# A change to a kernel

A Trainium2 kernel in raw Bass for eight cores. Each change is traced through the code before it is run; then its result is given, and at the end why.

## The inputs

From the reference program:

~~~python
kernel_name = 'mk_seq_postln_d1_jaxref_r8_890d24'
_drawn_inputs = setup_inputs
def setup_inputs(seed: int=0):
    np.random.seed(seed)
    _w = jnp.asarray
    def _L0_attn_setup():
        import jax, jax.numpy as jnp
        import numpy as np
        B, S, HID = (2, 256, 256)
        NH, D_NOPE, D_ROPE, D_Q, D_V, LORA = (16, 128, 64, 192, 128, 64)
        SCALE = D_Q ** (-0.5)
        EPS = 1e-06
        def _rms_norm(x, weight, eps=EPS):
            xf = x.astype(jnp.float32)
            var = jnp.mean(xf * xf, axis=-1, keepdims=True)
            return (weight * (xf * jax.lax.rsqrt(var + eps))).astype(x.dtype)
        def _rotate_half(x):
            half = x.shape[-1] // 2
            return jnp.concatenate([-x[..., half:], x[..., :half]], axis=-1)
        key = jax.random.key(seed)
        ks = jax.random.split(key, 5)
        return {'hidden_states': jax.random.normal(ks[0], (B, S, HID), dtype=jnp.float32), 'Wq': jax.random.normal(ks[1], (NH * D_Q, HID), dtype=jnp.float32) * 0.02, 'Wkva': jax.random.normal(ks[2], (LORA + D_ROPE, HID), dtype=jnp.float32) * 0.02, 'kv_a_norm_weight': jnp.ones((LORA,), dtype=jnp.float32), 'Wkvb': jax.random.normal(ks[3], (NH * (D_NOPE + D_V), LORA), dtype=jnp.float32) * 0.02, 'Wo': jax.random.normal(ks[4], (HID, NH * D_V), dtype=jnp.float32) * 0.02, 'cos': jnp.ones((1, D_ROPE), dtype=jnp.float32), 'sin': jnp.zeros((1, D_ROPE), dtype=jnp.float32)}
    _L0_attn_in = _L0_attn_setup()
    def _L0_ffn_setup():
        import jax, jax.numpy as jnp
        import numpy as np
        DIM_IN = 256
        DIM_HIDDEN = 1024
        key = jax.random.key(seed)
        k_x, k_g, k_u, k_d = jax.random.split(key, 4)
        s_in = 1.0 / np.sqrt(DIM_IN)
        s_hid = 1.0 / np.sqrt(DIM_HIDDEN)
        x = jax.random.normal(k_x, (4, 256, DIM_IN), dtype=jnp.float32)
        w_gate = jax.random.uniform(k_g, (DIM_HIDDEN, DIM_IN), jnp.float32, -s_in, s_in)
        w_up = jax.random.uniform(k_u, (DIM_HIDDEN, DIM_IN), jnp.float32, -s_in, s_in)
        w_down = jax.random.uniform(k_d, (DIM_IN, DIM_HIDDEN), jnp.float32, -s_hid, s_hid)
        return {'x': x, 'w_gate': w_gate, 'w_up': w_up, 'w_down': w_down}
    _L0_ffn_in = _L0_ffn_setup()
    _d = {'L0_attn_hidden_states': _L0_attn_in['hidden_states'], 'L0_attn_Wq': _L0_attn_in['Wq'], 'L0_attn_Wkva': _L0_attn_in['Wkva'], 'L0_attn_kv_a_norm_weight': _L0_attn_in['kv_a_norm_weight'], 'L0_attn_Wkvb': _L0_attn_in['Wkvb'], 'L0_attn_Wo': _L0_attn_in['Wo'], 'L0_attn_cos': _L0_attn_in['cos'], 'L0_attn_sin': _L0_attn_in['sin'], 'L0_ffn_w_gate': _L0_ffn_in['w_gate'], 'L0_ffn_w_up': _L0_ffn_in['w_up'], 'L0_ffn_w_down': _L0_ffn_in['w_down']}
    _x0 = _d['L0_attn_hidden_states']
    _d['L0_attn_hidden_states'] = jax.random.normal(jax.random.fold_in(jax.random.key(seed), 1), (8, 256, 256), dtype=_x0.dtype)
    del _x0
    return _d
def setup_inputs(seed=0):
    import zlib
    import numpy as np
    out = dict(_drawn_inputs(seed))
    spreads = {'L0_attn_kv_a_norm_weight': (1.0, 0.6),
     'L0_attn_cos': (1.0, 0.6),
     'L0_attn_sin': (0.0, 0.8)}
    factors = {'L0_attn_Wq': 8.0}
    for name, (base, spread) in spreads.items():
        noise = np.random.default_rng([zlib.crc32(name.encode()), seed]).standard_normal(out[name].shape)
        drawn = base * np.exp(spread * noise) if base else spread * noise
        out[name] = jnp.asarray(drawn.astype(out[name].dtype))
    for name, factor in factors.items():
        out[name] = (out[name] * factor).astype(out[name].dtype)
    return out
~~~

## The kernel

This version passes the check below.

~~~python
from contextlib import ExitStack
import numpy as np
import concourse.bass as bass
from concourse import mybir
from concourse.alu_op_type import AluOpType as ALU
F32 = mybir.dt.float32
F32R = mybir.dt.float32r
ACT = mybir.ActivationFunctionType
N_CORES = 8
P = 128
S, HID = 256, 256
NH, NOPE, ROPE, DV, LORA = 16, 128, 64, 128, 64
DQ = NOPE + ROPE
FF = 1024
NT = S // P
NC = HID // P
NP = NH // 2
NJ = FF // P
NL = 4
ND = 2
WF = 2 * 2 * NC * P
A_SLOTS, B_SLOTS, F_SLOTS = 4, 3, 3
PROJECTED = {NP - 2: [0], NP - 1: [1, 2, 3]}
SPLIT_IN = [[], [0], [1], [2], [3], [4], [], []]
FIRST_POOL = 5
SCALE = float(DQ) ** -0.5
RMS_EPS = 1e-6
LN_EPS = 1e-5
MASKED = -3.0e38
TOP = 3.4e38
CAUSAL = 3 * P
WA_K, WA_PE, WA = 2 * HID, 2 * HID + 2 * LORA, 2 * HID + 2 * LORA + NC * 2 * ROPE
HALF = ROPE // 2
AT_SIN, AT_NORM, LINE = ROPE, 2 * ROPE, 2 * ROPE + LORA
ROW_SAME, ROW_SWAP, ROW = LORA, LORA + ROPE, LORA + 2 * ROPE
WB_O, WB = 2 * LORA, 2 * LORA + 2 * HID
def layer(nc, xt_in, wkva, line_in, wa, wb, wff, out):
    with ExitStack() as ctx:
        def sb(name, shape, dt=F32):
            return ctx.enter_context(nc.sbuf_tensor(name, shape, dt))
        def pb(name, shape):
            return ctx.enter_context(nc.psum_tensor(name, shape, F32))
        def sem(name):
            return ctx.enter_context(nc.semaphore(name))
        warm = sb("warm", [P, S], F32R)
        ident = sb("ident", [P, P])
        mask = sb("mask", [P, 2 * P])
        ones = sb("ones", [P, P])
        line = sb("line", [1, LINE])
        row = sb("row", [P, ROW])
        cs_sq = sb("cs_sq", [1, 2 * ROPE])
        cs_prod = sb("cs_prod", [1, ROPE])
        spread = sb("spread", [P, ROW])
        k_raw, k_swap = (sb(n, [P, NT, ROPE]) for n in ("k_raw", "k_swap"))
        mhalf = sb("mhalf", [P, 2])
        wkvat = sb("wkvat", [P, NC, P])
        wa_raw = sb("wa_raw", [P, A_SLOTS, WA])
        wb_raw = sb("wb_raw", [P, B_SLOTS, WB])
        ff_raw = sb("ff_raw", [P, F_SLOTS, WF])
        a_hi, a_lo = (sb(f"a_{n}", [P, NC, NH, P], F32R) for n in ("hi", "lo"))
        b_hi, b_lo = (sb(f"b_{n}", [P, NP, HID], F32R) for n in ("hi", "lo"))
        ff_hi, ff_lo = (sb(f"ff_{n}", [P, NL + ND, WF], F32R) for n in ("hi", "lo"))
        xt = sb("xt", [P, NC, S])
        xt_hi, xt_lo = (sb(f"xt_{n}", [P, NC, S], F32R) for n in ("hi", "lo"))
        ckv = sb("ckv", [P, NT, P])
        squares = sb("squares", [P, NT, LORA])
        ssq, msq, rms = (sb(n, [P, NT]) for n in ("ssq", "msq", "rms"))
        kt = sb("kt", [P, P])
        kt_hi, kt_lo = (sb(f"kt_{n}", [P, S], F32R) for n in ("hi", "lo"))
        q0 = sb("q0", [P, 2, 2, P])
        q1_hi, q1_lo = (sb(f"q1_{n}", [P, 2, 2, P], F32R) for n in ("hi", "lo"))
        prob = sb("prob", [P, 2, 2, CAUSAL])
        nmax, rowsum, rrow = (sb(n, [P, 2, 2, NT]) for n in ("nmax", "rowsum", "rrow"))
        pt = sb("pt", [P, 2, CAUSAL])
        o_hi, o_lo = (sb(f"o_{n}", [P, NP, S], F32R) for n in ("hi", "lo"))
        res = sb("res", [P, NT, HID])
        stats = sb("stats", [P, NT, 6])
        moments = sb("moments", [P, NT, 2])
        vareps, rstd = sb("vareps", [P, NT]), sb("rstd", [P, NT])
        x1, y = sb("x1", [P, NT, HID]), sb("y", [P, NT, HID])
        x1t_hi, x1t_lo = (sb(f"x1t_{n}", [P, NC, S], F32R) for n in ("hi", "lo"))
        act_g = sb("act_g", [P, 2, S])
        h_sum = sb("h_sum", [P, 2, S])
        h_hi, h_lo = o_hi, o_lo
        q_ps = pb("q_ps", [P, 2, S])
        s_ps = [pb(f"s_ps{h}", [P, 512]) for h in range(2)]
        t_ps = [pb(f"t_ps{h}", [P, 512]) for h in range(2)]
        o_ps = pb("o_ps", [P, 2, S])
        o_bank = o_ps[:, :, :].rearrange("p h s -> p (h s)")
        early_q_ps = o_ps
        a_ps = pb("a_ps", [P, 512])
        b_ps = pb("b_ps", [P, 512])
        ckv_ps, kt_ps, spread_ps = t_ps[1], t_ps[0], b_ps
        out_ps = [a_ps, q_ps[:, :, :].rearrange("p h s -> p (h s)")]
        x1t_ps = t_ps
        gu_ps = [s_ps[0], s_ps[1], t_ps[0], t_ps[1]]
        dn_ps = [o_bank, b_ps]
        line_loaded, xt_loaded, wkva_loaded = (sem(f"{n}_loaded") for n in ("line", "xt", "wkva"))
        wa_loaded = [sem(f"wa{s}_loaded") for s in range(NP)]
        wb_loaded = [sem(f"wb{s}_loaded") for s in range(NP)]
        ff_loaded = [sem(f"ff{i}_loaded") for i in range(NL + ND)]
        stored = sem("stored")
        zeroed, ident_ready, mask_ready, mhalf_ready, warm_ready = (
            sem(f"{n}") for n in ("zeroed", "ident_ready", "mask_ready", "mhalf_ready", "warm_ready"))
        row_products, row_ready, spread_done, spread_ready, k_swapped = (
            sem(n) for n in ("row_products", "row_ready", "spread_done", "spread_ready", "k_swapped"))
        ckv_done, ckv_ready, ssq_ready, msq_ready, rms_ready, c_ready = (
            sem(n) for n in ("ckv_done", "ckv_ready", "ssq_ready", "msq_ready", "rms_ready", "c_ready"))
        kt_done, kt_hi_ready, kt_lo_ready, xt_hi_ready, xt_lo_ready = (
            sem(n) for n in ("kt_done", "kt_hi_ready", "kt_lo_ready", "xt_hi_ready", "xt_lo_ready"))
        a_done, a_hi_ready, a_lo_ready, pe_hi_ready, pe_lo_ready = (
            sem(n) for n in ("a_done", "a_hi_ready", "a_lo_ready", "pe_hi_ready", "pe_lo_ready"))
        b_done, b_hi_ready, b_lo_ready = sem("b_done"), sem("b_hi_ready"), sem("b_lo_ready")
        q_done, q_act_ready, q_lo_ready = sem("q_done"), sem("q_act_ready"), sem("q_lo_ready")
        s_done, max_ready, exp_ready, rrow_ready, prob_ready, t_done, pt_ready = (
            [sem(f"{n}{h}") for h in range(2)] for n in (
                "s_done", "max_ready", "exp_ready", "rrow_ready", "prob_ready", "t_done", "pt_ready"))
        o_done, o_hi_ready, o_lo_ready = (sem(n) for n in ("o_done", "o_hi_ready", "o_lo_ready"))
        gu_hi_ready, gu_lo_ready, dn_hi_ready, dn_lo_ready = (
            sem(n) for n in ("gu_hi_ready", "gu_lo_ready", "dn_hi_ready", "dn_lo_ready"))
        late_hi_ready, late_lo_ready = sem("late_hi_ready"), sem("late_lo_ready")
        out_done, sum_ready, stats_ready, moments_ready, vareps_ready, rstd_ready, x1_ready, y_ready = (
            sem(n) for n in ("out_done", "sum_ready", "stats_ready", "moments_ready", "vareps_ready", "rstd_ready",
                             "x1_ready", "y_ready"))
        x1t_done, x1t_hi_ready, x1t_lo_ready = sem("x1t_done"), sem("x1t_hi_ready"), sem("x1t_lo_ready")
        gu_done, tanh_ready, gated, h_ready, h_hi_ready, h_lo_ready, dn_done = (
            sem(n) for n in ("gu_done", "tanh_ready", "gated", "h_ready", "h_hi_ready", "h_lo_ready", "dn_done"))
        def a_fold(to, s):
            return to[:, :, 2 * s:2 * s + 2, 0:LORA]
        def a_rope(to, s):
            return to[:, :, 2 * s:2 * s + 2, LORA:P]
        def q_bank(s):
            return early_q_ps if s == 1 else q_ps
        def o_of_ps(s):
            return (s_ps[0] if s == NP - 2 else o_bank)[:, 0:S]
        def fold_bank(s):
            return s_ps[0] if s == 1 else a_ps
        def fold_of_ps(s):
            return fold_bank(s)[:, 0:NC * P].rearrange("p (c h l) -> p c h l", c=NC, h=2)
        def rope_of_raw(s):
            return wa_raw[:, s % A_SLOTS, WA_PE:WA].rearrange("p (c h d) -> p c h d", c=NC, h=2)
        def gu_of(parts, g, c, j):
            at = ((j % 2 * 2 + g) * NC + c) * P
            return parts[:, j // 2, at:at + P]
        def chunk_of(parts, n):
            return parts[:, n // 2, n % 2 * (WF // 2):(n % 2 + 1) * (WF // 2)]
        def raw_of(n):
            return ff_raw[:, n // 2 % F_SLOTS, n % 2 * (WF // 2):(n % 2 + 1) * (WF // 2)]
        def dn_of(parts, j):
            return parts[:, NL + j // 4, j % 4 * HID:(j % 4 + 1) * HID]
        block = ctx.enter_context(nc.Block())
        @block.sync
        def _(sp):
            def load_a(s):
                if s >= A_SLOTS:
                    sp.wait_ge(a_done, s - A_SLOTS + 1)
                    sp.wait_ge(pe_lo_ready, s - A_SLOTS + 1)
                sp.dma_start(wa_raw[:, s % A_SLOTS, :], wa[s]).then_inc(wa_loaded[s], 16)
            def load_b(s):
                if s >= B_SLOTS:
                    sp.wait_ge(b_done, s - B_SLOTS + 1)
                sp.dma_start(wb_raw[:, s % B_SLOTS, :], wb[s]).then_inc(wb_loaded[s], 16)
            def load_f(i):
                if i >= F_SLOTS:
                    sp.wait_ge(gu_lo_ready, min(2 * (i - F_SLOTS + 1), FIRST_POOL))
                if i == F_SLOTS + 2:
                    sp.wait_ge(late_lo_ready, 1)
                sp.dma_start(ff_raw[:, i % F_SLOTS, :], wff[i]).then_inc(ff_loaded[i], 16)
            sp.dma_start(wkvat[:, :, :], wkva).then_inc(wkva_loaded, 16)
            sp.dma_start(xt[:, :, :], xt_in).then_inc(xt_loaded, 16)
            for s in range(A_SLOTS):
                load_a(s)
            load_b(0)
            load_b(1)
            load_a(4)
            load_f(0)
            load_a(5)
            load_b(2)
            load_a(6)
            load_f(1)
            load_b(3)
            load_a(7)
            load_b(4)
            load_f(2)
            load_b(5)
            load_b(6)
            load_f(3)
            load_b(7)
            load_f(4)
            load_f(5)
            for t in range(NT):
                sp.wait_ge(y_ready, t + 1)
                sp.dma_start(out[t * P:(t + 1) * P, :], y[:, t, :]).then_inc(stored, 16)
            sp.wait_ge(stored, 16 * NT)
        @block.tensor
        def _(pe):
            def three(ps, w_hi, w_lo, m_hi, m_lo, start, stop):
                nc.tensor.matmul(ps, w_hi, m_hi, start=start, stop=False)
                nc.tensor.matmul(ps, w_hi, m_lo, start=False, stop=False)
                return nc.tensor.matmul(ps, w_lo, m_hi, start=False, stop=stop)
            def keep_busy(n, ps):
                for _ in range(n):
                    nc.tensor.matmul(ps[:, 0:S], warm[:, 0:P], warm[:, :], start=True, stop=True)
            def fold_a(s):
                pe.wait_ge(wa_loaded[s], 16)
                if s >= 2:
                    pe.wait_ge(a_lo_ready, 1 if s == 2 else s)
                for c in range(NC):
                    for h in range(2):
                        at = (c * 2 + h) * LORA
                        last = nc.tensor.matmul(fold_bank(s)[:, at:at + LORA],
                                                wa_raw[:, s % A_SLOTS, h * HID + c * P:h * HID + (c + 1) * P],
                                                wa_raw[:, s % A_SLOTS, WA_K + h * LORA:WA_K + (h + 1) * LORA],
                                                start=True, stop=True)
                last.then_inc(a_done, 1)
            def queries(s):
                pe.wait_ge(xt_lo_ready, 1)
                if s >= 2:
                    pe.wait_ge(q_lo_ready, 1 if s == 2 else s)
                pe.wait_ge(a_lo_ready, s + 1)
                pe.wait_ge(pe_lo_ready, s + 1)
                for h in range(2):
                    n = 2 * s + h
                    for c in range(NC):
                        last = three(q_bank(s)[:, h, :], a_hi[:, c, n, :], a_lo[:, c, n, :], xt_hi[:, c, :], xt_lo[:, c, :],
                                     c == 0, c == NC - 1)
                last.then_inc(q_done, 1)
            def scores(s):
                pe.wait_ge(q_lo_ready, s + 1)
                i = s % 2
                for h in range(2):
                    if s >= 1:
                        pe.wait_ge(max_ready[h], s)
                    nc.tensor.matmul(s_ps[h][:, 0:P], q0[:, i, h, :], kt[:, :], start=True, stop=True)
                    last = three(s_ps[h][:, P:CAUSAL], q1_hi[:, i, h, :], q1_lo[:, i, h, :], kt_hi[:, :], kt_lo[:, :],
                                 True, True)
                    last.then_inc(s_done[h], 1)
            def transposes(s):
                for h in range(2):
                    if s >= 1:
                        pe.wait_ge(pt_ready[h], s)
                    pe.wait_ge(prob_ready[h], s + 1)
                    for i in range(3):
                        last = nc.tensor.transpose(t_ps[h][:, i * P:(i + 1) * P],
                                                   prob[:, s % 2, h, i * P:(i + 1) * P], ident[:, :])
                    last.then_inc(t_done[h], 1)
            def values(s):
                for h in range(2):
                    pe.wait_ge(pt_ready[h], s + 1)
                if s == NP - 2:
                    pe.wait_ge(max_ready[0], NP)
                elif s >= 1:
                    pe.wait_ge(o_lo_ready, min(s, NP - 2))
                for k in range(NT):
                    cols = slice(0, S) if k == 0 else slice(S, CAUSAL)
                    for h in range(2):
                        last = nc.tensor.matmul(o_of_ps(s)[h * LORA:(h + 1) * LORA, k * P:S], ckv[:, k, 0:LORA],
                                                pt[:, h, cols], start=(k == 0), stop=(k == NT - 1))
                last.then_inc(o_done, 1)
            def fold_b(s):
                pe.wait_ge(wb_loaded[s], 16)
                if s >= 1:
                    pe.wait_ge(b_lo_ready, s)
                for h in range(2):
                    last = nc.tensor.matmul(b_ps[h * LORA:(h + 1) * LORA, 0:HID],
                                            wb_raw[:, s % B_SLOTS, h * LORA:(h + 1) * LORA],
                                            wb_raw[:, s % B_SLOTS, WB_O + h * HID:WB_O + (h + 1) * HID],
                                            start=True, stop=True)
                last.then_inc(b_done, 1)
            def project(pairs, tiles=range(NT)):
                for s in pairs:
                    pe.wait_ge(o_lo_ready, s + 1)
                    pe.wait_ge(b_lo_ready, s + 1)
                    for t in tiles:
                        cols = slice(t * P, (t + 1) * P)
                        last = three(out_ps[t][:, 0:HID], o_hi[:, s, cols], o_lo[:, s, cols], b_hi[:, s, :],
                                     b_lo[:, s, :], False, s == NP - 1)
                        if s == NP - 1:
                            last.then_inc(out_done, 1)
            def residual(ps, of, t):
                nc.tensor.matmul(ps[t][:, 0:HID], ident[:, :], of[:, t, :], start=True, stop=False)
            def input_residual():
                pe.wait_ge(q_lo_ready, NP)
                for t in range(NT):
                    for c in range(NC):
                        nc.tensor.matmul(out_ps[t][:, c * P:(c + 1) * P], xt[:, c, t * P:(t + 1) * P], ident[:, :],
                                         start=(c == 0), stop=False, is_transpose=True)
            def down(t, chunks):
                for j in chunks:
                    pe.wait_ge(dn_lo_ready, j // 2 + 1)
                    pe.wait_ge(h_lo_ready, j + 1)
                    cols = slice(t * P, (t + 1) * P)
                    last = three(dn_ps[t][:, 0:HID], h_hi[:, j, cols], h_lo[:, j, cols], dn_of(ff_hi, j), dn_of(ff_lo, j),
                                 False, j == NJ - 1)
                    if j == NJ - 1:
                        last.then_inc(dn_done, 1)
            pe.wait_ge(warm_ready, 1)
            keep_busy(12, t_ps[0])
            pe.wait_ge(row_ready, 1)
            nc.tensor.matmul(spread_ps[:, 0:ROW], ones[:, :], row[:, :], start=True, stop=True)\
                .then_inc(spread_done, 1)
            keep_busy(5, t_ps[0])
            pe.wait_ge(wkva_loaded, 16)
            pe.wait_ge(xt_loaded, 16)
            for t in range(NT):
                for c in range(NC):
                    last = nc.tensor.matmul(ckv_ps[:, t * P:(t + 1) * P], xt[:, c, t * P:(t + 1) * P], wkvat[:, c, :],
                                            start=(c == 0), stop=(c == NC - 1))
            last.then_inc(ckv_done, 1)
            keep_busy(5, t_ps[0])
            fold_a(0)
            fold_a(1)
            pe.wait_ge(c_ready, 1)
            pe.wait_ge(ident_ready, 1)
            for t in range(NT):
                last = nc.tensor.transpose(kt_ps[:, t * P:(t + 1) * P], ckv[:, t, :], ident[:, :])
            last.then_inc(kt_done, 1)
            queries(0)
            queries(1)
            fold_a(2)
            pe.wait_ge(kt_lo_ready, 1)
            scores(0)
            queries(2)
            fold_a(3)
            scores(1)
            fold_b(0)
            for s in range(NP):
                transposes(s)
                if s == NP - 3:
                    input_residual()
                if s + 2 < NP:
                    scores(s + 2)
                if s + 3 < NP:
                    queries(s + 3)
                if s + 4 < NP:
                    fold_a(s + 4)
                if s + 1 < NP:
                    fold_b(s + 1)
                project(PROJECTED.get(s, []), [0])
                values(s)
            project(range(4, NP), [0])
            project(range(NP), [1])
            for t in range(NT):
                if t == 1:
                    keep_busy(10, s_ps[0])
                pe.wait_ge(x1_ready, t + 1)
                for c in range(NC):
                    last = nc.tensor.transpose(x1t_ps[t][:, c * P:(c + 1) * P], x1[:, t, c * P:(c + 1) * P],
                                               ident[:, :])
                last.then_inc(x1t_done, 1)
                residual(dn_ps, x1, t)
            pe.wait_ge(x1t_hi_ready, NT)
            for j in range(NJ):
                if j < FIRST_POOL:
                    pe.wait_ge(gu_lo_ready, j + 1)
                else:
                    pe.wait_ge(late_lo_ready, j - FIRST_POOL + 1)
                if j >= len(gu_ps):
                    pe.wait_ge(h_ready, j - len(gu_ps) + 1)
                for g in range(2):
                    ps = gu_ps[j % len(gu_ps)][:, g * S:(g + 1) * S]
                    for c in range(NC):
                        nc.tensor.matmul(ps, gu_of(ff_hi, g, c, j), x1t_hi[:, c, :], start=(c == 0), stop=False)
                        nc.tensor.matmul(ps, gu_of(ff_lo, g, c, j), x1t_hi[:, c, :], start=False, stop=False)
                    if j == 0 and g == 0:
                        pe.wait_ge(x1t_lo_ready, NT)
                    for c in range(NC):
                        last = nc.tensor.matmul(ps, gu_of(ff_hi, g, c, j), x1t_lo[:, c, :], start=False,
                                                stop=(c == NC - 1))
                last.then_inc(gu_done, 1)
            down(0, range(NJ - 1))
            down(1, [0])
            down(0, [NJ - 1])
            down(1, range(1, NJ))
        @block.scalar
        def _(act):
            def copy(to, of):
                return nc.scalar.activation(to, of, ACT.Copy)
            def fold_hi(s):
                act.wait_ge(a_done, s + 1)
                copy(a_fold(a_hi, s), fold_of_ps(s)).then_inc(a_hi_ready, 1)
            def q_parts(s):
                act.wait_ge(q_done, s + 1)
                copy(q0[:, s % 2, :, :], q_bank(s)[:, :, 0:P])
                copy(q1_hi[:, s % 2, :, :], q_bank(s)[:, :, P:S]).then_inc(q_act_ready, 1)
            def exps(s, h):
                act.wait_ge(max_ready[h], s + 1)
                i = s % 2
                for t, cols in ((0, slice(0, P)), (1, slice(P, CAUSAL))):
                    last = nc.scalar.activation(prob[:, i, h, cols], prob[:, i, h, cols], ACT.Exp,
                                                bias=nmax[:, i, h, t:t + 1], scale=-1.0,
                                                accum_out=rowsum[:, i, h, t:t + 1])
                last.then_inc(exp_ready[h], 1)
            def pt_copy(s):
                act.wait_ge(t_done[0], s + 1)
                copy(pt[:, 0, :], t_ps[0][:, 0:CAUSAL]).then_inc(pt_ready[0], 1)
            def o_high(s):
                act.wait_ge(o_done, s + 1)
                copy(o_hi[:, s, :], o_of_ps(s)).then_inc(o_hi_ready, 1)
            def b_high(s):
                act.wait_ge(b_done, s + 1)
                copy(b_hi[:, s, :], b_ps[:, 0:HID]).then_inc(b_hi_ready, 1)
            def gate_up_high(j):
                act.wait_ge(ff_loaded[j // 2], 16)
                copy(chunk_of(ff_hi, j), raw_of(j)).then_inc(gu_hi_ready, 1)
            act.dma_start(line[:, :], line_in).then_inc(line_loaded, 16)
            act.wait_ge(xt_loaded, 16)
            copy(xt_hi[:, :, :], xt[:, :, :]).then_inc(xt_hi_ready, 1)
            act.wait_ge(ckv_done, 1)
            for t in range(NT):
                last = nc.scalar.activation(squares[:, t, :], ckv_ps[:, t * P:t * P + LORA], ACT.Square,
                                            accum_out=ssq[:, t:t + 1])
            last.then_inc(ssq_ready, 1)
            copy(k_raw[:, :, :], ckv_ps[:, 0:NT * P].rearrange("p (t d) -> p t d", t=NT)[:, :, LORA:P])\
                .then_inc(ckv_ready, 1)
            fold_hi(0)
            fold_hi(1)
            act.wait_ge(kt_done, 1)
            copy(kt[:, :], kt_ps[:, 0:P])
            copy(kt_hi[:, :], kt_ps[:, 0:S]).then_inc(kt_hi_ready, 1)
            q_parts(0)
            q_parts(1)
            fold_hi(2)
            for h in range(2):
                exps(0, h)
            q_parts(2)
            fold_hi(3)
            for h in range(2):
                exps(1, h)
            b_high(0)
            for s in range(NP):
                pt_copy(s)
                if s >= 1:
                    o_high(s - 1)
                for j in SPLIT_IN[s]:
                    gate_up_high(j)
                if s + 2 < NP:
                    exps(s + 2, 0)
                if s == NP - 3:
                    b_high(s + 1)
                if s + 2 < NP:
                    exps(s + 2, 1)
                if s + 3 < NP:
                    q_parts(s + 3)
                if s + 4 < NP:
                    fold_hi(s + 4)
                if s + 1 < NP and s != NP - 3:
                    b_high(s + 1)
            o_high(NP - 1)
            for t in range(NT):
                act.wait_ge(x1t_done, t + 1)
                copy(x1t_hi[:, :, t * P:(t + 1) * P], x1t_ps[t][:, 0:NC * P].rearrange("p (c s) -> p c s", c=NC))\
                    .then_inc(x1t_hi_ready, 1)
            for j in range(NJ + 1):
                if j < NJ:
                    act.wait_ge(gu_done, j + 1)
                    if j >= 2:
                        act.wait_ge(h_ready, j - 1)
                    nc.scalar.activation(act_g[:, j % 2, :], gu_ps[j % len(gu_ps)][:, 0:S], ACT.Tanh, scale=0.5)\
                        .then_inc(tanh_ready, 1)
                if j >= 1:
                    act.wait_ge(h_ready, j)
                    copy(h_hi[:, j - 1, :], h_sum[:, (j - 1) % 2, :]).then_inc(h_hi_ready, 1)
        @block.vector
        def _(dve):
            tt, stt = nc.vector.tensor_tensor, nc.vector.scalar_tensor_tensor
            def low(to, of, high):
                return tt(to, of, high.bitcast(F32), ALU.subtract)
            def fold_lo(s):
                dve.wait_ge(a_hi_ready, s + 1)
                low(a_fold(a_lo, s), fold_of_ps(s), a_fold(a_hi, s)).then_inc(a_lo_ready, 1)
            def q_low(s):
                dve.wait_ge(q_act_ready, s + 1)
                low(q1_lo[:, s % 2, :, :], q_bank(s)[:, :, P:S], q1_hi[:, s % 2, :, :]).then_inc(q_lo_ready, 1)
            def maxima(s, h):
                dve.wait_ge(s_done[h], s + 1)
                if s == 0 and h == 0:
                    dve.wait_ge(mask_ready, 1)
                i = s % 2
                for t, cols in ((0, slice(0, P)), (1, slice(P, CAUSAL))):
                    last = nc.vector.tensor_tensor_reduce(
                        out=prob[:, i, h, cols], in0=s_ps[h][:, cols], in1=mask[:, (1 - t) * P:2 * P], scale=-SCALE,
                        scalar=TOP, op0=ALU.add, op1=ALU.min, accum_out=nmax[:, i, h, t:t + 1])
                last.then_inc(max_ready[h], 1)
            def row_reciprocals(s, h):
                dve.wait_ge(exp_ready[h], s + 1)
                nc.vector.reciprocal(rrow[:, s % 2, h, :], rowsum[:, s % 2, h, :]).then_inc(rrow_ready[h], 1)
            def pt_copy(s):
                dve.wait_ge(t_done[1], s + 1)
                nc.vector.tensor_copy(pt[:, 1, :], t_ps[1][:, 0:CAUSAL]).then_inc(pt_ready[1], 1)
            def o_low(s):
                dve.wait_ge(o_hi_ready, s + 1)
                low(o_lo[:, s, :], o_of_ps(s), o_hi[:, s, :]).then_inc(o_lo_ready, 1)
            def b_low(s):
                dve.wait_ge(b_hi_ready, s + 1)
                low(b_lo[:, s, :], b_ps[:, 0:HID], b_hi[:, s, :]).then_inc(b_lo_ready, 1)
            def gate_up_low(j):
                dve.wait_ge(gu_hi_ready, j + 1)
                low(chunk_of(ff_lo, j), raw_of(j), chunk_of(ff_hi, j)).then_inc(gu_lo_ready, 1)
            def moments_of(i, ps, done, t):
                dve.wait_ge(done, t + 1)
                nc.vector.bn_stats(stats[:, t, :], ps[t][:, 0:HID]).then_inc(stats_ready, 1)
                dve.wait_ge(stats_ready, i * NT + t + 1)
                nc.vector.bn_aggr(moments[:, t, :], stats[:, t, :]).then_inc(moments_ready, 1)
                dve.wait_ge(moments_ready, i * NT + t + 1)
                nc.vector.tensor_scalar(vareps[:, t:t + 1], moments[:, t, 1:2], LN_EPS, None, ALU.add)\
                    .then_inc(vareps_ready, 1)
            def scale_to(i, ps, t, to, ready):
                dve.wait_ge(rstd_ready, i * NT + t + 1)
                nc.vector.tensor_scalar(to[:, t, :], ps[t][:, 0:HID], moments[:, t, 0:1], rstd[:, t:t + 1],
                                        ALU.subtract, ALU.mult).then_inc(ready, 1)
            nc.vector.memset(warm[:, :].bitcast(F32), 0.0).then_inc(warm_ready, 1)
            nc.vector.memset(ones[:, :], 1.0)
            nc.vector.memset(row[:, :], 0.0).then_inc(row_products, 1)
            dve.wait_ge(line_loaded, 16)
            tt(cs_sq[:, :], line[:, 0:2 * ROPE], line[:, 0:2 * ROPE], ALU.mult).then_inc(row_products, 1)
            tt(cs_prod[:, :], line[:, 0:ROPE], line[:, AT_SIN:AT_NORM], ALU.mult).then_inc(row_products, 1)
            dve.wait_ge(row_products, 3)
            nc.vector.tensor_copy(row[0:1, 0:LORA], line[:, AT_NORM:LINE])
            for k in range(2):
                at, other = k * HALF, ROPE + (1 - k) * HALF
                tt(row[0:1, ROW_SAME + at:ROW_SAME + at + HALF], cs_sq[:, at:at + HALF], cs_sq[:, other:other + HALF],
                   ALU.add)
            for k in range(2):
                last = tt(row[0:1, ROW_SWAP + k * HALF:ROW_SWAP + (k + 1) * HALF], cs_prod[:, HALF:], cs_prod[:, 0:HALF],
                          ALU.subtract)
            last.then_inc(row_ready, 1)
            dve.wait_ge(xt_hi_ready, 1)
            low(xt_lo[:, :, :], xt[:, :, :], xt_hi[:, :, :]).then_inc(xt_lo_ready, 1)
            dve.wait_ge(spread_done, 1)
            nc.vector.tensor_copy(spread[:, :], spread_ps[:, 0:ROW]).then_inc(spread_ready, 1)
            dve.wait_ge(ssq_ready, 1)
            nc.vector.tensor_scalar(msq[:, :], ssq[:, :], 1.0 / LORA, RMS_EPS, ALU.mult, ALU.add).then_inc(msq_ready, 1)
            dve.wait_ge(ckv_ready, 1)
            dve.wait_ge(spread_ready, 1)
            for k in range(2):
                swap = spread[:, ROW_SWAP:ROW_SWAP + HALF].unsqueeze(1).broadcast_to([P, NT, HALF])
                tt(k_swap[:, :, k * HALF:(k + 1) * HALF], k_raw[:, :, (1 - k) * HALF:(2 - k) * HALF], swap, ALU.mult)
            same = spread[:, ROW_SAME:ROW_SWAP].unsqueeze(1).broadcast_to([P, NT, ROPE])
            tt(ckv[:, :, LORA:P], k_raw[:, :, :], same, ALU.mult).then_inc(k_swapped, 1)
            dve.wait_ge(k_swapped, 1)
            tt(ckv[:, :, LORA:P], ckv[:, :, LORA:P], k_swap[:, :, :], ALU.add)
            dve.wait_ge(rms_ready, 1)
            for t in range(NT):
                last = stt(ckv[:, t, 0:LORA], ckv_ps[:, t * P:t * P + LORA], rms[:, t:t + 1], spread[:, 0:LORA], ALU.mult,
                           ALU.mult)
            last.then_inc(c_ready, 1)
            fold_lo(0)
            fold_lo(1)
            dve.wait_ge(kt_hi_ready, 1)
            low(kt_lo[:, :], kt_ps[:, 0:S], kt_hi[:, :]).then_inc(kt_lo_ready, 1)
            q_low(0)
            q_low(1)
            fold_lo(2)
            for h in range(2):
                maxima(0, h)
            for h in range(2):
                row_reciprocals(0, h)
            q_low(2)
            fold_lo(3)
            for h in range(2):
                maxima(1, h)
            for h in range(2):
                row_reciprocals(1, h)
            b_low(0)
            for s in range(NP):
                pt_copy(s)
                if s >= NP - 3:
                    o_low(s - 1)
                if s + 2 < NP:
                    for h in range(2):
                        maxima(s + 2, h)
                if 1 <= s < NP - 3:
                    o_low(s - 1)
                for j in SPLIT_IN[s]:
                    gate_up_low(j)
                if s + 2 < NP:
                    row_reciprocals(s + 2, 0)
                if s == NP - 3:
                    b_low(s + 1)
                if s + 2 < NP:
                    row_reciprocals(s + 2, 1)
                if s + 3 < NP:
                    q_low(s + 3)
                if s + 4 < NP:
                    fold_lo(s + 4)
                if s + 1 < NP and s != NP - 3:
                    b_low(s + 1)
            o_low(NP - 1)
            def x1t_low(t):
                cols = slice(t * P, (t + 1) * P)
                dve.wait_ge(x1t_hi_ready, t + 1)
                low(x1t_lo[:, :, cols], x1t_ps[t][:, 0:NC * P].rearrange("p (c s) -> p c s", c=NC), x1t_hi[:, :, cols])\
                    .then_inc(x1t_lo_ready, 1)
            moments_of(0, out_ps, out_done, 0)
            scale_to(0, out_ps, 0, x1, x1_ready)
            moments_of(0, out_ps, out_done, 1)
            x1t_low(0)
            scale_to(0, out_ps, 1, x1, x1_ready)
            x1t_low(1)
            def h_low(j):
                dve.wait_ge(h_hi_ready, j + 1)
                low(h_lo[:, j, :], h_sum[:, j % 2, :], h_hi[:, j, :]).then_inc(h_lo_ready, 1)
            for j in range(NJ):
                i, ps = j % 2, gu_ps[j % len(gu_ps)]
                dve.wait_ge(tanh_ready, j + 1)
                stt(act_g[:, i, :], act_g[:, i, :], 1.0, ps[:, 0:S], ALU.add, ALU.mult).then_inc(gated, 1)
                if j >= 1:
                    h_low(j - 1)
                dve.wait_ge(gated, j + 1)
                if j >= 2:
                    dve.wait_ge(h_lo_ready, j - 1)
                stt(h_sum[:, i, :], act_g[:, i, :], 0.5, ps[:, S:2 * S], ALU.mult, ALU.mult).then_inc(h_ready, 1)
            h_low(NJ - 1)
            for t in range(NT):
                moments_of(1, dn_ps, dn_done, t)
                scale_to(1, dn_ps, t, y, y_ready)
        @block.gpsimd
        def _(pool):
            def keep(to, of):
                return nc.gpsimd.tensor_scalar(to, of, 1.0, 1.0, ALU.mult, ALU.mult)
            def low(to, of, high):
                return nc.gpsimd.tensor_tensor(to, of, high.bitcast(F32), ALU.subtract)
            def rope_parts(s):
                pool.wait_ge(wa_loaded[s], 16)
                keep(a_rope(a_hi, s), rope_of_raw(s)).then_inc(pe_hi_ready, 1)
                pool.wait_ge(pe_hi_ready, s + 1)
                low(a_rope(a_lo, s), rope_of_raw(s), a_rope(a_hi, s)).then_inc(pe_lo_ready, 1)
            def normalise(s, h):
                pool.wait_ge(rrow_ready[h], s + 1)
                i = s % 2
                for t, cols in ((0, slice(0, P)), (1, slice(P, CAUSAL))):
                    last = nc.gpsimd.tensor_scalar(prob[:, i, h, cols], prob[:, i, h, cols], rrow[:, i, h, t:t + 1],
                                                   1.0, ALU.mult, ALU.mult)
                last.then_inc(prob_ready[h], 1)
            def late_parts(j):
                pool.wait_ge(ff_loaded[j // 2], 16)
                keep(chunk_of(ff_hi, j), raw_of(j)).then_inc(late_hi_ready, 1)
                pool.wait_ge(late_hi_ready, j - FIRST_POOL + 1)
                low(chunk_of(ff_lo, j), raw_of(j), chunk_of(ff_hi, j)).then_inc(late_lo_ready, 1)
            def down_parts(n):
                pool.wait_ge(ff_loaded[NL + n // 2], 16)
                keep(chunk_of(ff_hi, NJ + n), raw_of(NJ + n)).then_inc(dn_hi_ready, 1)
                pool.wait_ge(dn_hi_ready, n + 1)
                low(chunk_of(ff_lo, NJ + n), raw_of(NJ + n), chunk_of(ff_hi, NJ + n)).then_inc(dn_lo_ready, 1)
            def inverse_roots(i):
                for t in range(NT):
                    pool.wait_ge(vareps_ready, i * NT + t + 1)
                    nc.gpsimd.tensor_tensor(rstd[:, t:t + 1], vareps[:, t:t + 1], mhalf[:, t:t + 1], ALU.pow)\
                        .then_inc(rstd_ready, 1)
            nc.gpsimd.memset(ident[:, :], 0.0).then_inc(zeroed, 1)
            pool.wait_ge(zeroed, 1)
            nc.gpsimd.affine_select(out=ident[:, :], in_=ident[:, :], compare_op=ALU.not_equal, fill=1.0, base=0,
                                    pattern=[[-1, P]], channel_multiplier=1).then_inc(ident_ready, 1)
            nc.gpsimd.memset(mhalf[:, :], -0.5).then_inc(mhalf_ready, 1)
            nc.gpsimd.memset(mask[:, :], 0.0).then_inc(zeroed, 1)
            pool.wait_ge(zeroed, 2)
            nc.gpsimd.affine_select(out=mask[:, P:2 * P], in_=mask[:, P:2 * P], compare_op=ALU.is_ge, fill=MASKED,
                                    base=0, pattern=[[-1, P]], channel_multiplier=1).then_inc(mask_ready, 1)
            pool.wait_ge(msq_ready, 1)
            pool.wait_ge(mhalf_ready, 1)
            nc.gpsimd.tensor_tensor(rms[:, :], msq[:, :], mhalf[:, :], ALU.pow).then_inc(rms_ready, 1)
            rope_parts(0)
            rope_parts(1)
            rope_parts(2)
            rope_parts(3)
            for h in range(2):
                normalise(0, h)
            for s in range(NP):
                if s + 1 < NP:
                    for h in range(2):
                        normalise(s + 1, h)
                if s + 4 < NP:
                    rope_parts(s + 4)
            for j in range(FIRST_POOL, NJ - 1):
                late_parts(j)
            inverse_roots(0)
            late_parts(NJ - 1)
            for n in range(2 * ND):
                down_parts(n)
            inverse_roots(1)
def kernel(L0_attn_hidden_states, L0_attn_Wq, L0_attn_Wkva, L0_attn_kv_a_norm_weight, L0_attn_Wkvb, L0_attn_Wo,
           L0_attn_cos, L0_attn_sin, L0_ffn_w_gate, L0_ffn_w_up, L0_ffn_w_down):
    import concourse.bacc as bacc
    from concourse.bass_utils import run_bass_kernel_spmd
    def laid(a):
        return np.ascontiguousarray(a)
    xs = np.asarray(L0_attn_hidden_states)
    wq = np.asarray(L0_attn_Wq).reshape(NP, 2, DQ, HID)
    wkvb = np.asarray(L0_attn_Wkvb).reshape(NP, 2, NOPE + DV, LORA)
    wq_rope = wq[:, :, NOPE:].reshape(NP, 2, ROPE, NC, P).transpose(0, 4, 3, 1, 2)
    wa = np.concatenate([wq[:, :, :NOPE].transpose(0, 2, 1, 3).reshape(NP, P, 2 * HID),
                         wkvb[:, :, :NOPE].transpose(0, 2, 1, 3).reshape(NP, P, 2 * LORA),
                         wq_rope.reshape(NP, P, NC * 2 * ROPE)], axis=2)
    wo = np.asarray(L0_attn_Wo).reshape(HID, NP, 2, DV).transpose(1, 3, 2, 0)
    wb = np.concatenate([wkvb[:, 0, NOPE:], wkvb[:, 1, NOPE:], wo.reshape(NP, P, 2 * HID)], axis=2)
    gu = np.stack([np.asarray(w).reshape(NL, 2, P, NC, P).transpose(0, 4, 1, 3, 2)
                   for w in (L0_ffn_w_gate, L0_ffn_w_up)], axis=3).reshape(NL, P, WF)
    dn = np.asarray(L0_ffn_w_down).reshape(HID, NJ, P).transpose(1, 2, 0).reshape(ND, NJ // ND, P, HID)\
        .transpose(0, 2, 1, 3).reshape(ND, P, WF)
    wkvat = np.asarray(L0_attn_Wkva).T.reshape(NC, P, P).transpose(1, 0, 2)
    line = np.concatenate([np.asarray(L0_attn_cos), np.asarray(L0_attn_sin),
                           np.asarray(L0_attn_kv_a_norm_weight).reshape(1, LORA)], axis=1)
    shared = {"wkva": wkvat, "line": line, "wa": wa, "wb": wb, "wff": np.concatenate([gu, dn], axis=0)}
    cores = []
    for b in range(N_CORES):
        own = {"xt": xs[b].reshape(S, NC, P).transpose(2, 1, 0)}
        cores.append({f"{name}_dram": laid(a) for name, a in {**own, **shared}.items()})
    nc = bacc.Bacc("TRN2", target_bir_lowering=False)
    args = [nc.dram_tensor(name, a.shape, F32, kind="ExternalInput").ap() for name, a in cores[0].items()]
    out = nc.dram_tensor("out_dram", (S, HID), F32, kind="ExternalOutput").ap()
    layer(nc, *args, out)
    results = run_bass_kernel_spmd(nc, cores, core_ids=list(range(N_CORES))).results
    return np.stack([r["out_dram"] for r in results])
~~~

## The check

Each version is built for the chip and then run in the instruction-level simulator with its race detector on. The run must end, and the outputs must be finite and agree with the reference within bounds. A version can fail by a data race, a semaphore race, a deadlock, NaN or inf, wrong values, a read of memory that it has not written, or a refusal by the build. The simulator fills memory that was never written with NaN and refuses most reads of bytes that still belong to an earlier tile. The race detector takes semaphore waits and drains, with what follows from them, as order. Queue order serves between TensorE's matmuls and transposes, except in the row-tile case below; on another engine it does not order a compute instruction's write after an earlier compute instruction's read, whatever the distance. It also counts as data races, when nothing orders them, two engines on one PSUM bank and 32-partition quadrant, reads included; two matmuls from different row tiles of one tiling mode into one bank and quadrant; and two Pool instructions in which different Q7 cores both read or both write the same 16 partitions, the cores being counted from each operand's start partition. A wait on an engine's compute instruction covers its earlier compute instructions. Most reads of SBUF or PSUM bytes last written under another tensor's name are refused, padding included.

## Change 1, to the kernel above

~~~diff
--- before.py
+++ after.py
@@ -23,6 +23,7 @@
 PROJECTED = {NP - 2: [0], NP - 1: [1, 2, 3]}
 SPLIT_IN = [[], [0], [1], [2], [3], [4], [], []]
 FIRST_POOL = 5
+BY_TOKENS = 2
 SCALE = float(DQ) ** -0.5
 RMS_EPS = 1e-6
 LN_EPS = 1e-5
@@ -80,7 +81,7 @@
         x1, y = sb("x1", [P, NT, HID]), sb("y", [P, NT, HID])
         x1t_hi, x1t_lo = (sb(f"x1t_{n}", [P, NC, S], F32R) for n in ("hi", "lo"))
         act_g = sb("act_g", [P, 2, S])
-        h_sum = sb("h_sum", [P, 2, S])
+        h_sum = sb("h_sum", [P, BY_TOKENS + 2, S])
         h_hi, h_lo = o_hi, o_lo
         q_ps = pb("q_ps", [P, 2, S])
         s_ps = [pb(f"s_ps{h}", [P, 512]) for h in range(2)]
@@ -95,6 +96,7 @@
         x1t_ps = t_ps
         gu_ps = [s_ps[0], s_ps[1], t_ps[0], t_ps[1]]
         dn_ps = [o_bank, b_ps]
+        ht_ps = out_ps
         line_loaded, xt_loaded, wkva_loaded = (sem(f"{n}_loaded") for n in ("line", "xt", "wkva"))
         wa_loaded = [sem(f"wa{s}_loaded") for s in range(NP)]
         wb_loaded = [sem(f"wb{s}_loaded") for s in range(NP)]
@@ -119,6 +121,7 @@
         gu_hi_ready, gu_lo_ready, dn_hi_ready, dn_lo_ready = (
             sem(n) for n in ("gu_hi_ready", "gu_lo_ready", "dn_hi_ready", "dn_lo_ready"))
         late_hi_ready, late_lo_ready = sem("late_hi_ready"), sem("late_lo_ready")
+        ht_done, ht_hi_ready, ht_lo_ready = sem("ht_done"), sem("ht_hi_ready"), sem("ht_lo_ready")
         out_done, sum_ready, stats_ready, moments_ready, vareps_ready, rstd_ready, x1_ready, y_ready = (
             sem(n) for n in ("out_done", "sum_ready", "stats_ready", "moments_ready", "vareps_ready", "rstd_ready",
                              "x1_ready", "y_ready"))
@@ -142,6 +145,10 @@
         def gu_of(parts, g, c, j):
             at = ((j % 2 * 2 + g) * NC + c) * P
             return parts[:, j // 2, at:at + P]
+        def pair_of(parts, g, c):
+            return parts[:, 0, :].rearrange("p (j g c f) -> p g c j f", j=2, g=2, c=NC)[:, g, c, :, :]
+        def h_slot(j):
+            return j if j < BY_TOKENS else BY_TOKENS + j % 2
         def chunk_of(parts, n):
             return parts[:, n // 2, n % 2 * (WF // 2):(n % 2 + 1) * (WF // 2)]
         def raw_of(n):
@@ -288,7 +295,10 @@
             def down(t, chunks):
                 for j in chunks:
                     pe.wait_ge(dn_lo_ready, j // 2 + 1)
-                    pe.wait_ge(h_lo_ready, j + 1)
+                    if j < BY_TOKENS:
+                        pe.wait_ge(ht_lo_ready, j + 1)
+                    else:
+                        pe.wait_ge(h_lo_ready, j - BY_TOKENS + 1)
                     cols = slice(t * P, (t + 1) * P)
                     last = three(dn_ps[t][:, 0:HID], h_hi[:, j, cols], h_lo[:, j, cols], dn_of(ff_hi, j), dn_of(ff_lo, j),
                                  False, j == NJ - 1)
@@ -307,8 +317,9 @@
                     last = nc.tensor.matmul(ckv_ps[:, t * P:(t + 1) * P], xt[:, c, t * P:(t + 1) * P], wkvat[:, c, :],
                                             start=(c == 0), stop=(c == NC - 1))
             last.then_inc(ckv_done, 1)
+            keep_busy(9, t_ps[0])
+            fold_a(0)
             keep_busy(5, t_ps[0])
-            fold_a(0)
             fold_a(1)
             pe.wait_ge(c_ready, 1)
             pe.wait_ge(ident_ready, 1)
@@ -340,17 +351,29 @@
                 values(s)
             project(range(4, NP), [0])
             project(range(NP), [1])
-            for t in range(NT):
-                if t == 1:
-                    keep_busy(10, s_ps[0])
+            def turn(t):
                 pe.wait_ge(x1_ready, t + 1)
                 for c in range(NC):
                     last = nc.tensor.transpose(x1t_ps[t][:, c * P:(c + 1) * P], x1[:, t, c * P:(c + 1) * P],
                                                ident[:, :])
                 last.then_inc(x1t_done, 1)
                 residual(dn_ps, x1, t)
-            pe.wait_ge(x1t_hi_ready, NT)
-            for j in range(NJ):
+            def gate_up_tokens(t):
+                pe.wait_ge(gu_lo_ready, BY_TOKENS)
+                pe.wait_ge(x1t_hi_ready, t + 1)
+                tok = slice(t * P, (t + 1) * P)
+                for g in range(2):
+                    ps = gu_ps[t][:, g * S:(g + 1) * S]
+                    for c in range(NC):
+                        nc.tensor.matmul(ps, x1t_hi[:, c, tok], pair_of(ff_hi, g, c), start=(c == 0), stop=False)
+                        nc.tensor.matmul(ps, x1t_hi[:, c, tok], pair_of(ff_lo, g, c), start=False, stop=False)
+                    if g == 0:
+                        pe.wait_ge(x1t_lo_ready, t + 1)
+                    for c in range(NC):
+                        last = nc.tensor.matmul(ps, x1t_lo[:, c, tok], pair_of(ff_hi, g, c), start=False,
+                                                stop=(c == NC - 1))
+                last.then_inc(gu_done, 1)
+            def gate_up(j):
                 if j < FIRST_POOL:
                     pe.wait_ge(gu_lo_ready, j + 1)
                 else:
@@ -360,14 +383,27 @@
                 for g in range(2):
                     ps = gu_ps[j % len(gu_ps)][:, g * S:(g + 1) * S]
                     for c in range(NC):
-                        nc.tensor.matmul(ps, gu_of(ff_hi, g, c, j), x1t_hi[:, c, :], start=(c == 0), stop=False)
-                        nc.tensor.matmul(ps, gu_of(ff_lo, g, c, j), x1t_hi[:, c, :], start=False, stop=False)
-                    if j == 0 and g == 0:
-                        pe.wait_ge(x1t_lo_ready, NT)
-                    for c in range(NC):
-                        last = nc.tensor.matmul(ps, gu_of(ff_hi, g, c, j), x1t_lo[:, c, :], start=False,
-                                                stop=(c == NC - 1))
+                        last = three(ps, gu_of(ff_hi, g, c, j), gu_of(ff_lo, g, c, j), x1t_hi[:, c, :], x1t_lo[:, c, :],
+                                     c == 0, c == NC - 1)
                 last.then_inc(gu_done, 1)
+            def turn_back():
+                pe.wait_ge(h_ready, BY_TOKENS)
+                for j in range(BY_TOKENS):
+                    for t in range(NT):
+                        last = nc.tensor.transpose(ht_ps[j][:, t * P:(t + 1) * P],
+                                                   h_sum[:, t, j * P:(j + 1) * P], ident[:, :])
+                last.then_inc(ht_done, 1)
+            turn(0)
+            keep_busy(3, s_ps[0])
+            gate_up_tokens(0)
+            turn(1)
+            keep_busy(3, t_ps[0])
+            gate_up_tokens(1)
+            gate_up(2)
+            gate_up(3)
+            turn_back()
+            for j in range(4, NJ):
+                gate_up(j)
             down(0, range(NJ - 1))
             down(1, [0])
             down(0, [NJ - 1])
@@ -458,9 +494,13 @@
                         act.wait_ge(h_ready, j - 1)
                     nc.scalar.activation(act_g[:, j % 2, :], gu_ps[j % len(gu_ps)][:, 0:S], ACT.Tanh, scale=0.5)\
                         .then_inc(tanh_ready, 1)
-                if j >= 1:
+                if j - 1 >= BY_TOKENS:
                     act.wait_ge(h_ready, j)
-                    copy(h_hi[:, j - 1, :], h_sum[:, (j - 1) % 2, :]).then_inc(h_hi_ready, 1)
+                    copy(h_hi[:, j - 1, :], h_sum[:, h_slot(j - 1), :]).then_inc(h_hi_ready, 1)
+                if j == 3:
+                    act.wait_ge(ht_done, 1)
+                    for k in range(BY_TOKENS):
+                        copy(h_hi[:, k, :], ht_ps[k][:, 0:S]).then_inc(ht_hi_ready, 1)
         @block.vector
         def _(dve):
             tt, stt = nc.vector.tensor_tensor, nc.vector.scalar_tensor_tensor
@@ -599,18 +639,25 @@
             scale_to(0, out_ps, 1, x1, x1_ready)
             x1t_low(1)
             def h_low(j):
-                dve.wait_ge(h_hi_ready, j + 1)
-                low(h_lo[:, j, :], h_sum[:, j % 2, :], h_hi[:, j, :]).then_inc(h_lo_ready, 1)
+                dve.wait_ge(h_hi_ready, j - BY_TOKENS + 1)
+                low(h_lo[:, j, :], h_sum[:, h_slot(j), :], h_hi[:, j, :]).then_inc(h_lo_ready, 1)
+            def ht_low(j):
+                dve.wait_ge(ht_hi_ready, j + 1)
+                low(h_lo[:, j, :], ht_ps[j][:, 0:S], h_hi[:, j, :]).then_inc(ht_lo_ready, 1)
             for j in range(NJ):
                 i, ps = j % 2, gu_ps[j % len(gu_ps)]
                 dve.wait_ge(tanh_ready, j + 1)
                 stt(act_g[:, i, :], act_g[:, i, :], 1.0, ps[:, 0:S], ALU.add, ALU.mult).then_inc(gated, 1)
-                if j >= 1:
+                if j - 1 >= BY_TOKENS:
                     h_low(j - 1)
                 dve.wait_ge(gated, j + 1)
-                if j >= 2:
-                    dve.wait_ge(h_lo_ready, j - 1)
-                stt(h_sum[:, i, :], act_g[:, i, :], 0.5, ps[:, S:2 * S], ALU.mult, ALU.mult).then_inc(h_ready, 1)
+                if j - 2 >= BY_TOKENS:
+                    dve.wait_ge(h_lo_ready, j - 1 - BY_TOKENS)
+                stt(h_sum[:, h_slot(j), :], act_g[:, i, :], 0.5, ps[:, S:2 * S], ALU.mult, ALU.mult)\
+                    .then_inc(h_ready, 1)
+                if j == 3:
+                    for k in range(BY_TOKENS):
+                        ht_low(k)
             h_low(NJ - 1)
             for t in range(NT):
                 moments_of(1, dn_ps, dn_done, t)
~~~

### Trace

1. Hunks in order.
- `BY_TOKENS = 2` is added.
- `h_sum` grows from 2 slots to 4.
- `ht_ps = out_ps` names `a_ps` and the `q_ps` bank again.
- Semaphores `ht_done`, `ht_hi_ready` and `ht_lo_ready` are added.
- `pair_of` is a strided view of `ff_hi`/`ff_lo`, and `h_slot` picks an `h_sum` slot.
- `down` waits on `ht_lo_ready` for chunks 0 and 1, and on `h_lo_ready` at `j - 1` for the others.
- The first `keep_busy` on `t_ps[0]` becomes 9, with 5 more between the folds.
- The tail on TensorE becomes `turn`, `gate_up_tokens`, `gate_up`, `turn_back`.
- ScalarE skips the `h_hi` copies of chunks 0 and 1 and copies them from `ht_ps` at j = 3.
- VectorE does the matching lows, with shifted counts.

2. Space. `h_sum` goes from 2048 to 4096 bytes per partition. The large buffers are `ff_hi/lo` 49152, `a_hi/lo` 32768, `b` 16384, `o` 16384, `wa_raw` 14336, `ff_raw` 12288 and `wb_raw` 7680. With the rest, the total is about 199.4 thousand bytes. The Trainium skill's SBUF page leaves about 208 KiB, so about 13 KiB remain. No PSUM tensor is added. About 102 semaphores are named, against the 256 on the core, of which some are reserved.

3. Early `keep_busy`. Does `keep_busy(9, t_ps[0])` touch a bank in use? `ckv_ps` is `t_ps[1]`. `kt_ps` is `t_ps[0]`, but its transposes come later on the same TensorE queue, and no other engine reads it before `kt_done`. Closed.

4. Layout of `pair_of`. `gu_of` places a block at `((j%2*2+g)*NC+c)*P`, so the order is j, g, c, f with sizes 2, 2, 2, 128: 1024 = WF. The rearrange has the same order, so `[:, g, c, :, :]` is [128, 2, 128] with a j step of 512 elements. The matmul has stationary `x1t_hi[:, c, tok]` (128 by 128), 256 moving columns, and output `gu_ps[t][:, g*S:(g+1)*S]` with 256 columns. The product has tokens on partitions and the hidden units of chunks 0 and 1 along the free axis. The moving operand has two free dims and the output one, with equal element counts. An operand is a start address with step/count pairs, so the hardware form allows it; whether the builder compares shapes is not printed. Both operands are F32R, as in `three`.

5. Accumulation. For g = 0 the first matmul carries start and the other five accumulate; the sixth stops. g = 1 starts in the same bank only after g = 0 is complete, so clearing its bits harms nothing. The products are hi·hi, hi·lo(weight) and lo·hi(weight), the same three as before. `gate_up` via `three` starts at c == 0 and stops at c == 1.

6. `turn` and `keep_busy` in the tail. `turn(0)` writes `t_ps[0]` and `o_bank`. `keep_busy(3, s_ps[0])`: the last reader of `s_ps[0]` was the low of pair 6, and `project` waited `o_lo_ready` 8. Then `gate_up_tokens(0)` waits `x1t_hi_ready` 1 and `x1t_lo_ready` 1. `turn(1)` writes `t_ps[1]` and `b_ps`. Does `keep_busy(3, t_ps[0])` now overwrite the transposed x1 of tile 0 while ScalarE or VectorE reads it? `pe.wait_ge(x1t_lo_ready, t + 1)` with t = 0 has already been passed, and VectorE's low itself followed `x1t_hi_ready` 1. Both reads are finished. ScalarE's read for tile 1 is of `t_ps[1]`, another bank. Closed.

7. Cycle before the loop. ScalarE copies tile 0 after `x1t_done` 1, then waits for 2. TensorE reaches `turn(1)` once VectorE has run `x1t_low(0)` and `scale_to` of tile 1. VectorE does them in the order moments 1, `x1t_low(0)`, `scale_to` 1, `x1t_low(1)`; each needs only earlier work. Pool's `inverse_roots(0)` is unchanged. No cycle.

8. Banks for chunks 2 and 3. `gate_up(2)` writes `t_ps[0]`, with its reads closed in step 6. `gate_up(3)` writes `t_ps[1]`; `gate_up_tokens(1)` waited `x1t_hi_ready` 2 and `x1t_lo_ready` 2. It also covers all of `x1t_hi/lo` that `gate_up` reads. `gate_up(4)` writes `s_ps[0]` after `h_ready` 1, and `gate_up(7)` writes `t_ps[1]` after `h_ready` 4; those follow both VectorE reads and the tanh.

9. ScalarE trips. j = 0 and 1: tanh only. j = 2: `gu_done` 3, `h_ready` 1, tanh. j = 3: `gu_done` 4, `h_ready` 2, tanh, then `h_ready` 3 and the copy of `h_hi[2]` from slot 2; then `ht_done` 1 and two copies. j = 8: `h_ready` 8, `h_hi[7]` from slot 3. Six `h_hi_ready` increments in all.

10. VectorE trips. j = 0, 1: slots 0, 1. j = 2: slot 2, `h_ready` 3. j = 3: `h_low(2)` waits `h_hi_ready` 1, met by ScalarE's j = 3 after `h_ready` 3; then slot 3, `h_ready` 4, then `ht_low(0)` and `ht_low(1)`. j = 4: `h_low(3)` waits `h_hi_ready` 2, from ScalarE's j = 4. It then waits `h_lo_ready` 1, which covers the reads of slot 2, and rewrites slot 2. j = 7: `h_lo_ready` 4 is chunk 5's low, the last reader of slot 3. Final low: `h_hi_ready` 6. Every count matches.

11. Does j = 3 lock the engines? `turn_back` needs `h_ready` 2, long given by VectorE, and lies behind `gate_up(3)`, which needs `gu_lo_ready` 4 only. So `ht_done` comes without any help from ScalarE's copies. ScalarE copies, then VectorE's `ht_low` runs. TensorE's `gate_up(5)` onward needs `h_ready` 2 to 4, all before `ht_low`. No cycle.

12. `turn_back` memory. Is `ht_ps` still being read as `out_ps`? `scale_to` for both tiles increments `x1_ready`, and `turn(1)` waited 2, so bank reads are over. `h_sum[:, t, j*P:(j+1)*P]` (tokens by hidden) goes to `ht_ps[j][:, t*P:(t+1)*P]`, hidden by tokens, the layout `down` takes. Slots 0 and 1 are written by VectorE before `h_ready` 2 and never rewritten. `ident` was waited for early. ScalarE reads `ht_ps[1]` while VectorE may read `ht_ps[0]`: separate banks. `ht_low(1)` waits `ht_hi_ready` 2, so one bank never has two readers. Each low has one PSUM input, which the Trainium skill's PSUM page allows.

13. `h_hi` is `o_hi`. The writes of chunks 0 and 1 come after `ht_done`, which follows every `project`; chunk 2's write follows `h_ready` 3, likewise later. The name is the same tensor.

14. `down`. Chunk 0 waits `ht_lo_ready` 1, chunk 1 waits 2, chunk 2 waits `h_lo_ready` 1, chunk 7 waits 6, the final value. The lows followed the highs, so both parts are written. `dn_ps` residuals were started in `turn`, as before.

15. Weighing. Riskiest is `keep_busy(3, t_ps[0])`, closed by `pe.wait_ge(x1t_lo_ready, t + 1)` in `gate_up_tokens(0)`. Next is the two-free-dim moving operand, whose counts agree. No ordering, count or layout fault was found; a pass is forecast, with the operand's shape at build as the residual doubt.

Verdict before the run: it passes the check (chance of passing: 88 in 100).

### Result

The version passed the check. It also gave the right result on a Trainium2 chip.

## Why change 1 passed

A near version failed with a data race:

~~~text
PsumBankConflict: PSUM bank conflict (core 0): DVE READ(a_ps) and the earlier Activation READ(a_ps) both use PSUM bank 6, partitions 0-31, and nothing orders them: the earlier instruction is Activation instruction #101 and engine DVE is only synchronized with Activation instructions through #100.
Prior Instruction I-1039 : ACT Activation out=[dt.float32r@o_hi_set+256:[[2048, 128], [1, 256]]] in=[dt.float32@a_ps_set+256:[[512, 128], [1, 256]], 0, 1, 0] func=ActivationFunctionType.Copy  update:S[ht_hi_ready]++1
[cut]
~~~

From that version to this one:

~~~diff
--- before.py
+++ after.py
@@ -97,5 +97,5 @@
         gu_ps = [s_ps[0], s_ps[1], t_ps[0], t_ps[1]]
         dn_ps = [o_bank, b_ps]
-        ht_ps = a_ps
+        ht_ps = out_ps
         line_loaded, xt_loaded, wkva_loaded = (sem(f"{n}_loaded") for n in ("line", "xt", "wkva"))
         wa_loaded = [sem(f"wa{s}_loaded") for s in range(NP)]
@@ -391,5 +391,5 @@
                 for j in range(BY_TOKENS):
                     for t in range(NT):
-                        last = nc.tensor.transpose(ht_ps[:, j * S + t * P:j * S + (t + 1) * P],
+                        last = nc.tensor.transpose(ht_ps[j][:, t * P:(t + 1) * P],
                                                    h_sum[:, t, j * P:(j + 1) * P], ident[:, :])
                 last.then_inc(ht_done, 1)
@@ -501,5 +501,5 @@
                     act.wait_ge(ht_done, 1)
                     for k in range(BY_TOKENS):
-                        copy(h_hi[:, k, :], ht_ps[:, k * S:(k + 1) * S]).then_inc(ht_hi_ready, 1)
+                        copy(h_hi[:, k, :], ht_ps[k][:, 0:S]).then_inc(ht_hi_ready, 1)
         @block.vector
         def _(dve):
@@ -644,5 +644,5 @@
             def ht_low(j):
                 dve.wait_ge(ht_hi_ready, j + 1)
-                low(h_lo[:, j, :], ht_ps[:, j * S:(j + 1) * S], h_hi[:, j, :]).then_inc(ht_lo_ready, 1)
+                low(h_lo[:, j, :], ht_ps[j][:, 0:S], h_hi[:, j, :]).then_inc(ht_lo_ready, 1)
             for j in range(NJ):
                 i, ps = j % 2, gu_ps[j % len(gu_ps)]
~~~

The place most likely to break is the hand-over of the transposed chunks 0 and 1 from ScalarE to VectorE. ScalarE issues two copies back to back, `copy(h_hi[:, k, :], ht_ps[k][:, 0:S])`, while VectorE's `ht_low(0)` waits only for `ht_hi_ready` 1. It may therefore read chunk 0 while ScalarE still reads chunk 1. `ht_ps = out_ps` makes this safe: `out_ps` is `a_ps` and the `q_ps` bank, so the overlapping reads use different banks. `ht_low(1)` waits for count 2, which covers both copies.

The near version had `ht_ps = a_ps`, with chunk k at columns `k * S:(k + 1) * S` of one bank. Its message shows ScalarE instruction #101 reading `a_ps_set+256`, the second chunk, with VectorE synchronized only through #100. The VectorE instruction is cut from the message; it is likely `ht_low(0)`. The columns are disjoint, but the deciding rule, in the message and on the Trainium skill's PSUM page, goes by bank and 32-partition quadrant, reads against reads included.

The new `keep_busy(3, t_ps[0])` is safe because `gate_up_tokens(0)` has already waited for `x1t_lo_ready` 1, after both reads of tile 0. The deep `h_sum` keeps slots 0 and 1 unrewritten for `turn_back`.

The trace in hindsight. Step 12 decided it: "separate banks" for the two overlapping reads, and `ht_low(1)` held to `ht_hi_ready` 2.

Step 8 holds for chunk 7 too. `gate_up(7)` rewrites the bank of chunk 3, and `h_ready` 4 does follow that chunk's reads, so the words hold; the counts there are right.

Step 11 holds: `gate_up` waits for `h_ready` only from j = 4, so `gate_up(3)` itself waits for `gu_lo_ready` 4 only.

Step 1 is false in "The first `keep_busy` on `t_ps[0]` becomes 9": the first stays at 12, and it is the third, just before `fold_a(0)`, that goes from 5 to 9. Nothing later rests on it. 

Step 4 left open whether the builder accepts the moving operand with two free dims; the pass settles that. The space total in step 2 was rounded, with about 13 KiB to spare.

To carry over. When one engine copies several chunks out of PSUM back to back and another follows chunk by chunk on its semaphore, check that chunks which can overlap in time lie in different banks or 32-partition quadrants; disjoint columns of one bank and quadrant are not enough.
